# A change to a kernel

A Trainium2 kernel in raw Bass. Each change is traced through the code before it is run; then its result is given, and at the end why.

## The inputs

From the reference program:

~~~python
kernel_name = 'mk_flamingo_gated_d4_seqx_r4_f0add8'
~~~

The reference program's inputs, by name, type and shape:

~~~text
x: float32 [8, 256, 256]
ctx_768: float32 [8, 77, 192]
mask_BxS_bf1: bool [8, 256]
mask_BxS2_bf1: bool [8, 77]
g_xattn: float32 [4]
g_ffn: float32 [4]
L0_xattn_Wq: float32 [256, 128]
L0_xattn_Wk: float32 [192, 128]
L0_xattn_Wv: float32 [192, 256]
L0_xattn_W_film_in: float32 [256, 512]
L0_xattn_b_film_in: float32 [512]
L0_xattn_W_film_out: float32 [256, 512]
L0_xattn_b_film_out: float32 [512]
L0_xattn_g_norm_in: float32 [256]
L0_xattn_b_norm_in: float32 [256]
L0_xattn_g_norm_out: float32 [256]
L0_xattn_b_norm_out: float32 [256]
L0_xattn_g_ffn: float32 [256]
L0_xattn_b_ffn: float32 [256]
L0_xattn_W1: float32 [256, 1024]
L0_xattn_b1: float32 [1024]
L0_xattn_W2: float32 [1024, 256]
L0_xattn_b2: float32 [256]
L0_xattn_log_dt: float32 [256]
L0_xattn_A_re: float32 [256, 64]
L0_xattn_A_im: float32 [256, 64]
L0_xattn_C_re: float32 [256, 64]
L0_xattn_C_im: float32 [256, 64]
L0_xattn_D_skip: float32 [256]
L0_xattn_mod_gate: float32 []
L0_ffn_w_router: float32 [256, 8]
L0_ffn_w1: float32 [8, 256, 1024]
L0_ffn_b1: float32 [8, 1024]
L0_ffn_w2: float32 [8, 1024, 256]
L0_ffn_b2: float32 [8, 256]
L1_xattn_w_q: float32 [256, 1024]
L1_xattn_w_k: float32 [192, 1024]
L1_xattn_w_v: float32 [192, 1024]
L1_xattn_w_out: float32 [1024, 256]
L1_xattn_b_out: float32 [256]
L1_ffn_W1: float32 [8, 256, 1024]
L1_ffn_b1: float32 [8, 1024]
L1_ffn_W2: float32 [8, 1024, 256]
L1_ffn_b2: float32 [8, 256]
L1_ffn_Wr: float32 [256, 8]
L1_ffn_br: float32 [8]
L2_xattn_Wq: float32 [256, 1024]
L2_xattn_Wk: float32 [192, 1024]
L2_xattn_Wv: float32 [192, 1024]
L2_xattn_Wout: float32 [1024, 256]
L2_xattn_bout: float32 [256]
L2_ffn_router_w: float32 [8, 256]
L2_ffn_gate_w: float32 [8, 704, 256]
L2_ffn_up_w: float32 [8, 704, 256]
L2_ffn_down_w: float32 [8, 256, 704]
L3_xattn_Wq: float32 [256, 512]
L3_xattn_Wk: float32 [192, 512]
L3_xattn_Wv: float32 [192, 512]
L3_xattn_Wo: float32 [512, 256]
L3_xattn_bo: float32 [256]
L3_ffn_Wg: float32 [16, 256]
L3_ffn_We_gate: float32 [16, 128, 256]
L3_ffn_We_up: float32 [16, 128, 256]
L3_ffn_We_down: float32 [16, 256, 128]
L3_ffn_Ws_gate: float32 [512, 256]
L3_ffn_Ws_up: float32 [512, 256]
L3_ffn_Ws_down: float32 [256, 512]
L3_ffn_Wsg: float32 [1, 256]
~~~

## The kernel

This version passes the check below. Parts that the changes do not touch are left out, as marked.

~~~python
import math
from contextlib import ExitStack
import concourse.bass as bass
from concourse import mybir
F32 = mybir.dt.float32
F16 = mybir.dt.float16
U32 = mybir.dt.uint32
U8 = mybir.dt.uint8
ALU = mybir.AluOpType
ACT = mybir.ActivationFunctionType
X = mybir.AxisListType.X
P = 128
B, S, D = 8, 256, 256
# ... lines 14 to 26 left out
SIN_SCALE = -6.2831850
# ... lines 28 to 38 left out
C_TRI, C_IOTA, C_K16, C_MASK, C_PH, C_PHR, C_REV, C_SPARE, NCST = 128, 256, 272, 288, 296, 300, 304, 432, 464
# ... lines 40 to 45 left out
def build(nc, a, out):
    ctx = ExitStack()
    with ctx:
# ... lines 49 to 69 left out
        cst = sb("consts", [P, NCST])
        ident, iota = cst[:, 0:P], cst[:, C_IOTA:C_IOTA + 16]
# ... lines 72 to 81 left out
        dsk = sb("skip", [P, D // 8])
# ... lines 83 to 86 left out
        arena = sb("arena", [P, ARENA])
        ps = ctx.enter_context(nc.psum_tensor("ps", [P, 8, 512], F32))
# ... lines 89 to 94 left out
        class Area:
            def __init__(self, at=0):
                self.at = at
            def f32(self, *dims):
# ... lines 99 to 102 left out
                return shaped(v, dims)
            def f16(self, *dims):
# ... lines 105 to 108 left out
                return shaped(v, dims)
        def shaped(v, dims):
            if len(dims) == 1:
                return v
            names = "abcde"[:len(dims)]
            return v.rearrange(f"p ({' '.join(names)}) -> p {' '.join(names)}",
                               **{n: d for n, d in zip(names, dims)})
        s_const = sem("const_loaded")
        s_x = sem("x_loaded")
        s_ang = sem("angles_ready")
        s_dft = sem("waves_ready")
# ... lines 120 to 130 left out
        s_end = [sem(f"stage_end_{e}") for e in ("pe", "act", "dve")]
# ... lines 132 to 141 left out
        def barrier(eng, me, stage):
            eng.drain().then_inc(s_end[me], 1)
            for s in s_end:
# ... lines 145 to 151 left out
        def bcast(v, n):
            return v.unsqueeze(1).to_broadcast([v.shape[0], n, v.shape[1]])
# ... lines 154 to 160 left out
        class Norm:
# ... lines 162 to 202 left out
            def act_stats(self, ts=slice(0, NT)):
                act.activation(sm[:, 7, 0:1], eps_t[:], ACT.Sqrt)
                act.wait_ge(self.var, self.rv + 1)
                act.activation(sm[:, 3, ts], sm[:, 2, ts], ACT.Sqrt, bias=eps_t[:, 0:1]).then_inc(self.std, 1)
# ... lines 207 to 218 left out
            def dve_tiles(self):
                if self.affine:
                    dve.wait_ge(kg.s_t, 2)
                    dve.tensor_copy(sm[:, 6, 0:2 * KD], ps[:, 7, 0::P])
                    dve.drain().then_inc(kg.s_k, 1)
# ... lines 224 to 231 left out
            def pe_tiles(self):
                if self.affine:
# ... lines 234 to 236 left out
                    m.then_inc(kg.s_t, 1)
# ... lines 238 to 252 left out
            def act_hi(self, p):
                act.wait_ge(self.full, self.rt + p + 1)
                if self.affine:
                    for c in range(KD):
                        m = act.activation(self.halves(p, 0)[:, c, :], self.bank(p)[:, c, :], ACT.Identity,
                                           scale=self.affine[0][:, c:c + 1], bias=self.affine[1][:, c:c + 1])
                else:
                    m = act.activation(self.halves(p, 0), self.bank(p), ACT.Copy)
                m.then_inc(self.hi, 1)
            def act_tiles(self):
                act.wait_ge(self.var, self.rv + 2)
                if self.affine:
                    act.wait_ge(kg.s_k, 9)
                for p in range(self.PAIRS):
                    t = 2 * p + 1
                    act.activation(self.keep[:, t, :], self.src[:, t, :], ACT.Identity, scale=rstd[:, t:t + 1],
                                   bias=sm[:, 5, t:t + 1]).then_inc(self.xa, 1)
# ... lines 270 to 302 left out
        class Route:
            def __init__(self, name, layer):
# ... lines 305 to 334 left out
                self.nt, self.base, self.cum = (ar.f32(ne) for _ in range(3))
# ... lines 336 to 341 left out
                self.cp88 = shaped(self.cmp.rearrange("p a b -> p (a b)")[:, 0:ne * ne], (ne, ne))
# ... lines 343 to 352 left out
            def owners(self, at, n, cum):
                nth = iota16[0:1, 0:n].unsqueeze(2).to_broadcast([1, n, self.ne])
                dve.tensor_tensor(self.cmp[0:1, at:at + n], bcast(cum[0:1], n), nth, ALU.is_le)
            def places(self, pos):
# ... lines 357 to 361 left out
                dve.scalar_tensor_tensor(self.bs, self.bq, -2.0, self.base, ALU.mult, ALU.add)
# ... lines 363 to 385 left out
            def tiles(self):
# ... lines 387 to 392 left out
                if layer == 1:
                    dve.tensor_reduce(den[:, 1:2], total, X, ALU.add)
# ... lines 395 to 408 left out
                dve.tensor_reduce(self.base, self.c88, X, ALU.add)
                dve.tensor_reduce(self.bp, self.cp88, X, ALU.add)
                dve.drain()
                dve.tensor_tensor(self.cum, self.base, self.nt, ALU.add)
                self.places(pos)
                dve.tensor_tensor(self.pr, self.oh, self.pos2.unsqueeze(2).to_broadcast([P, NT, 2, ne]), ALU.mult)
                dve.drain()
                dve.tensor_reduce(tef, self.cmp[0:1], X, ALU.add)
                dve.tensor_reduce(self.slot, self.pr, X, ALU.add)
# ... lines 418 to 441 left out
                for c in range(4):
                    n = slice(8 * c, 8 * c + 8)
                    hi, lo = (v[:, 4 * c:4 * c + 4, :].rearrange("p t k -> p (t k)").unsqueeze(2)
                              for v in (self.thi, self.tlo))
                    dve.tensor_tensor(self.oh_hi[:, n, :], bcast(iota16[:, 0:cols], 8),
                                      hi.to_broadcast([P, 8, cols]), ALU.is_equal)
                    dve.tensor_tensor(self.oh_lo[:, n, :], bcast(iota16[:], 8), lo.to_broadcast([P, 8, P]), ALU.is_equal)
                    dve.drain().then_inc(self.s_oh, 1)
            def lists(self):
                ne, cols = self.ne, self.cols_
                ids, w = ps[:, 6, 0:cols], wgt[:, :, 0:ne].unsqueeze(2).to_broadcast([P, NT, 2, ne])
                dve.tensor_tensor(self.oh, self.oh, w, ALU.mult)
                dve.drain()
                dve.tensor_reduce(self.w2, self.oh, X, ALU.add)
# ... lines 456 to 464 left out
                spare_rows = cst[:, C_TOK + NT:C_TOK + NT + 2]
# ... lines 466 to 477 left out
                for h, to in enumerate((self.oh_tok, self.oh_hi)):
                    wv = self.wh[:, h].rearrange("p t k -> p (t k)").unsqueeze(2).to_broadcast([P, 2 * NT, GATHERS])
# ... lines 480 to 492 left out
            def pe_part(self):
# ... lines 494 to 496 left out
                for t in range(NT - 1):
                    rest = NT - 1 - t
                    src = self.h[:, t:t + 1, 0:ne].to_broadcast([P, rest, ne])
# ... lines 500 to 518 left out
            def act_part(self):
                act.wait_ge(self.arg, self.layer + 1)
                act.activation(self.e[:, :, 0:self.E], self.e[:, :, 0:self.E], ACT.Exp).then_inc(self.ex, 1)
                for t in range(NT):
                    if t % 4 == 0:
                        act.wait_ge(self.s_oh, 4 * self.layer + t // 4 + 1)
                    m = act.activation(self.oh_tok[:, 2 * t:2 * t + 2, :], self.oh_hi[:, 2 * t:2 * t + 2, :], ACT.Copy,
                                       scale=tok1[:, t:t + 1])
                    if t % 4 == 3:
                        m.then_inc(self.s_tk, 1)
            def dve_part(self):
# ... lines 530 to 541 left out
                m1 = self.mx[:, :, 0:1].to_broadcast([P, NT, ne])
                m2 = self.mx[:, :, 1:2].to_broadcast([P, NT, ne])
# ... lines 544 to 555 left out
                else:
                    io = bcast(iota[:, 0:ne], NT)
                    dve.tensor_tensor(s, io, self.ixf[:, :, 0:1].to_broadcast([P, NT, ne]), ALU.is_equal)
                    dve.tensor_tensor(t2, io, self.ixf[:, :, 1:2].to_broadcast([P, NT, ne]), ALU.is_equal)
# ... lines 560 to 563 left out
                dve.tensor_tensor(self.oh, iota[:, 0:ne].unsqueeze(1).unsqueeze(1).to_broadcast([P, NT, 2, ne]),
                                  self.ixf[:].unsqueeze(3).to_broadcast([P, NT, 2, ne]), ALU.is_equal)
                if layer == 3:
                    dve.tensor_tensor(self.less, bcast(iota, 16), iota.unsqueeze(2).to_broadcast([P, 16, 16]), ALU.is_lt)
# ... lines 568 to 570 left out
                if layer == 2:
                    dve.tensor_reduce(den, e[:, :, 0:ne], X, ALU.add)
# ... lines 573 to 575 left out
                if layer != 2:
                    dve.tensor_reduce(den, s, X, ALU.add)
# ... lines 578 to 582 left out
                dve.tensor_tensor(wgt[:, :, 0:ne], s, den.unsqueeze(2).to_broadcast([P, NT, ne]), ALU.mult)
# ... lines 584 to 602 left out
        class Ffn:
# ... lines 604 to 668 left out
            def pe_part(self, span=(0, NCH)):
# ... lines 670 to 680 left out
                def unit_up(i0, off, c, j):
                    n = self.unit(i0, off, c, j)
                    m = self.cols[j]
                    bk = self.bank(j)
                    pe.wait_ge(self.s_h, n + 1)
                    for g in range(2 if self.gated else 1):
                        for k in range(KD):
                            last = mm3(ps[0:m, bk + g, :],
# ... lines 689 to 691 left out
                def unit_down(i0, off, c, j):
# ... lines 693 to 697 left out
                    first = self.each or j == 0
                    final = self.each or j == self.nh - 1
                    if first:
                        pe.wait_ge(self.s_yfree, (n - self.units if self.each else step) + 1)
                    for q in range(Q):
# ... lines 703 to 706 left out
                        if first and self.b2_row is not None:
                            b2 = ex.bias2(off) if ex else b2m[:, 0, :]
                            pe.matmul(o, ones[0:33, :], b2, start=True, stop=False)
                        last = mm3(o, lambda h: self.hh[0:m, r, h, q * P:(q + 1) * P],
                                   lambda h: down(off, h, m, j),
                                   first and self.b2_row is None, final)
# ... lines 713 to 724 left out
            def act_part(self, span=(0, NCH), ahead=nothing):
                def unit_up(i0, off, c, j):
                    n = self.unit(i0, off, c, j)
                    m, r, bk = self.cols[j], j % self.R, self.bank(j)
# ... lines 729 to 732 left out
                    if self.bias1 is not None:
                        kw["bias"] = self.experts.bias1(off, j) if self.experts else b1c[:, self.bias1 + j:self.bias1 + j + 1]
                    to = self.hf[0:m, r, :] if self.gated else ps[0:m, bk, :]
                    act.activation(to, ps[0:m, bk, :], self.fn, scale=INV, **kw)\
# ... lines 737 to 739 left out
                    act.activation(self.hh[0:m, r, 0, :], ps[0:m, bk + 1 if self.gated else bk, :], ACT.Copy)\
                        .then_inc(self.s_hhi, 1)
                self.schedule(act.Fori, unit_up, nothing, nothing, nothing, span)
            def dve_part(self, span=(0, NCH), behind=nothing, beside=nothing):
                def unit_up(i0, off, c, j):
                    n = self.unit(i0, off, c, j)
                    m, r, bk = self.cols[j], j % self.R, self.bank(j)
                    hf = ps[0:m, bk + 1 if self.gated else bk, :]
# ... lines 748 to 772 left out
        class Sorted:
            R, CR, LAG = 4, 4, 3
            def __init__(self, name, cols, act_fn, gated, route, before=None):
# ... lines 776 to 791 left out
                if before is None:
# ... lines 793 to 804 left out
                    self.s_st = [sem(name + f"_rows_added_{c}") for c in range(2)]
# ... lines 806 to 808 left out
                else:
# ... lines 810 to 812 left out
                    self.s_st, self.s_yf = before.s_st, before.s_yf
# ... lines 814 to 864 left out
            def added(self, eng):
                for t in (NTILE - 1, NTILE - 2):
                    eng.wait_ge(self.s_st[t % 2], self.moved(t))
            def sp_part(self, sp, hook):
                sp.wait_ge(s_end[2], self.norm.stage)
# ... lines 870 to 949 left out
        class SortedACT:
            def __init__(self, F):
                self.F, self.slot_weights = F, nothing
            def turn(self, t):
                F, n = self.F, KD * self.F.rows(t)
                act.wait_ge(F.s_tf, F.tiles + t + 1)
                act.activation(F.xe[:, t % 2, 0, 0:n], ps[:, 6 + t % 2, 0:n], ACT.Copy).then_inc(F.s_th, 1)
            def up(self, t, j):
# ... lines 958 to 960 left out
                if F.gated:
                    act.activation(F.hf[0:m, r, 0:w], F.up_out(t, j, 0), F.fn, scale=INV).then_inc(F.s_act, 1)
                    act.wait_ge(F.s_upfree, n - F.units + 1)
                else:
                    act.activation(F.up_out(t, j, 0), F.up_out(t, j, 0), F.fn, scale=INV, bias=F.bias1(t % 2, j))\
                        .then_inc(F.s_act, 1)
                    act.wait_ge(F.s_act, n + 1)
                act.activation(F.hh[0:m, r, 0, 0:w], F.up_out(t, j, 1 if F.gated else 0), ACT.Copy).then_inc(F.s_hhi, 1)
# ... lines 969 to 995 left out
        class SortedPool:
# ... lines 997 to 1024 left out
            def add(self, t):
# ... lines 1026 to 1031 left out
                else:
                    pool.wait_ge(F.s_st[1 - k], F.moved(t - 1))
                    pool.memset(spare[:, 62:63], 0.0).then_inc(F.s_yf, 1)
                for q, n in enumerate(tile_columns(t)):
                    pool.indirect_dma_start(xacc, bass.IndirectOffsetOnAxis(ap=F.route.to[:, n:n + 1], axis=0),
                                            F.ysb[:, k, q * D:(q + 1) * D], None, compute_op=ALU.add)\
                        .then_inc(F.s_st[k], 16)
# ... lines 1039 to 1042 left out
        class Sparse:
            R, LAG = 4, 2
            def __init__(self, route, prev, other, shared):
# ... lines 1046 to 1060 left out
                self.s_rows = prev.s_in + prev.s_st
# ... lines 1062 to 1079 left out
            def sp_part(self, sp):
# ... lines 1081 to 1088 left out
                first = 0
                for i, (s_, n) in enumerate(self.loads):
                    e = sp.value_load(self.route.te[0:1, n:n + 1], min_val=0, max_val=15)
                    if i >= 8:
                        before = self.loads[i - 8][0]
                        for old in range(first, before):
                            self.store(sp, old)
                        first = before
# ... lines 1097 to 1099 left out
                for s_ in range(first, STEPS3):
# ... lines 1101 to 1182 left out
            def act_turn(self, s_):
# ... lines 1184 to 1186 left out
                act.activation(self.xe[:, s_ % 2, 0, :], ps[:, 6 + s_ % 2, :], ACT.Copy).then_inc(self.s_th, 1)
            def act_up(self, s_):
# ... lines 1189 to 1191 left out
                act.activation(self.hf[:, r, :], ps[:, r, 0:2 * P], ACT.Silu, scale=INV).then_inc(self.s_act, 1)
                act.wait_ge(self.s_upfree, self.F0 + s_ + 1)
                act.wait_ge(self.s_hfree, self.U0 + s_ + 1 - self.R)
                act.activation(self.hh[:, r, 0, :], ps[:, r, 2 * P:4 * P], ACT.Copy).then_inc(self.s_hhi, 1)
            def act_y(self, s_):
# ... lines 1197 to 1200 left out
                act.activation(self.ysb[:, r].rearrange("p k d -> p (k d)"), ps[:, 4 + r, :], ACT.Copy).then_inc(self.s_y, 1)
# ... lines 1202 to 1224 left out
        class Attn:
            def __init__(self, name, jobq, jobk, inner, dh, layer, merged, before=None):
# ... lines 1227 to 1231 left out
                self.scale = dh ** -0.5
# ... lines 1233 to 1303 left out
            def plan(self):
                G_ = self.G
                if self.merged:
                    self.first = [("kv", 0, e) for e in range(2 * self.NC + 10)]
                else:
                    self.first = [("k", 0, e) for e in range(self.NC // 4)] + \
                                 [("v", 0, e) for e in range(self.inner // 512)]
                self.first += [("q", 0, e) for e in range(self.NC // 2)]
                self.lead = [e for e in self.first if e[0] != "q" and (e[0] != "kv" or e[2] < 2 * self.NC)]
# ... lines 1313 to 1324 left out
                for k, b, g in self.first + [e for x_ in bodies for e in x_] + self.tail:
# ... lines 1326 to 1334 left out
            def walk(self, fori, eng):
                on_act = isinstance(eng, AttnACT)
                bodies, tail = (self.bodies_act, self.tail_act) if on_act else (self.bodies, self.tail)
                for e in self.first[len(self.lead):]:
# ... lines 1339 to 1376 left out
            def kv_entries(self, i):
                r = []
                if self.merged:
                    for c in range(self.NC):
                        for half in range(2):
                            n0 = half * (GA // 2)
                            def fill(bk, c=c, n0=n0):
                                for k in range(KC):
                                    m = mm3(ps[:, bk, 0:GA // 2], lambda h: self.wk(h, k, c),
                                            lambda h: ctxs[:, h, k, n0:n0 + GA // 2], k == 0, k == KC - 1)
                                return m
                            r.append((fill, [(lambda bk: ps[:, bk, 0:GA // 2],
                                              lambda h, c=c, n0=n0: self.k[:, h, c, n0:n0 + GA // 2], 0.5 * INV)]))
                    for kc, rows in enumerate(self.kc):
                        for half in range(2):
                            def fill(bk, kc=kc, rows=rows, half=half):
                                for k in range(KC):
                                    m = mm3(ps[0:rows, bk, :], lambda h: ctxs[:, h, k, kc * P:kc * P + rows],
                                            lambda h: self.wv(h, k, half * 512, 512), k == 0, k == KC - 1)
                                return m
                            r.append((fill, [(lambda bk, rows=rows: ps[0:rows, bk, :],
# ... lines 1398 to 1400 left out
                for c0 in range(0, self.NC, 4):
                    def fill(bk, c0=c0):
                        for c in range(4):
                            for k in range(KC):
                                m = mm3(ps[:, bk, c * G:(c + 1) * G], lambda h: self.wk(h, k, c0 + c),
# ... lines 1406 to 1408 left out
                    for b in range(self.hpc):
                        r0 = b * self.dh
                        dr.append((lambda bk, r0=r0: ps[r0:r0 + self.dh, bk, 0:4 * G].rearrange("p (c g) -> p c g", c=4),
                                   lambda h, r0=r0, b=b, c0=c0: self.k[r0:r0 + self.dh, h, c0:c0 + 4, b * G:(b + 1) * G], INV))
                    r.append((fill, dr))
                for half in range(self.inner // 512):
                    def fill(bk, half=half):
                        for k in range(KC):
                            m = mm3(ps[0:G, bk, :], lambda h: ctxs[:, h, k, bass.ds(i * G, G)],
                                    lambda h: self.wv(h, k, half * 512, 512), k == 0, k == KC - 1)
                        return m
                    r.append((fill, [(lambda bk: ps[0:G, bk, :],
                                      lambda h, half=half: self.v[0:G, h, half * 512:(half + 1) * 512], INV)]))
                return r
            def q_entries(self, i):
                r = []
                for c0 in range(0, self.NC, 2):
                    def fill(bk, c0=c0):
                        for c in range(2):
                            for k in range(KD):
                                m = mm3(ps[:, bk, c * S:(c + 1) * S], lambda h: self.wq(h, k, c0 + c),
                                        lambda h: xT[:, h, k, bass.ds(i * S, S)], k == 0, k == KD - 1)
                        return m
                    r.append((fill, [(lambda bk: ps[:, bk, :],
                                      lambda h, c0=c0: self.q[:, h, c0:c0 + 2, :].rearrange("p c n -> p (c n)"),
                                      (-3.0 if self.merged else -1.0) * self.scale * INV)]))
                return r
        class AttnPE:
# ... lines 1437 to 1484 left out
            def pv(self, g, bk, k):
                A = self.A
                if A.merged:
                    at = 0 if k == "pvhalf" else S
                    for kc in range(5):
                        rows = A.kc[kc]
                        m = mm3(ps[:, bk, at:at + S], lambda h: A.v[0:rows, h, kc, g * P:(g + 1) * P],
                                lambda h: A.pT[0:rows, g % 2, h, kc, :], kc == 0, kc == 4)
                else:
                    for c in range(2):
                        for b in range(2):
                            hd = 2 * c + b
                            col = (4 * g + hd) * A.dh
                            m = mm3(ps[b * 64:(b + 1) * 64, bk, c * S:(c + 1) * S],
# ... lines 1499 to 1501 left out
        class AttnACT:
            def __init__(self, A):
                self.A = A
            def event(self, k, b, g, i):
                A = self.A
                T, U, r = b * A.G + g + i * A.G, b * A.G + g, g % 2
                if k in ("kv", "k", "v", "q", "pv"):
                    key = (k, b, g)
                    act.wait_ge(A.s_pf, A.u(key, i) + 1)
                    for view, dst, scale in A.entry(k, b, g, i)[1] if k != "pv" else [A.odrain(g)]:
                        m = act.activation(dst(0), view(A.bank(key)), ACT.Copy, scale=scale)
                    m.then_inc(A.s_ph, 1)
                elif k == "scores":
                    for t in range(2):
                        act.wait_ge(A.s_ar, 2 * T + t + 1)
                        if A.merged:
                            act.activation(A.pr[:, r, t, :].rearrange("p (a n) -> p a n", a=2),
                                           ps[:, 2 * t:2 * t + 2, 0:GA // 2], ACT.Exp,
                                           scale=-1.0, bias=A.mx[:, r, t, 0:1],
                                           accum_out=A.sm[:, r, t, 0:1])
                            act.drain().then_inc(A.s_ex, 1)
                        else:
                            for h in range(4):
                                m = act.activation(A.pr[:, r, t, h, :], ps[:, 2 * r + t, h * G:(h + 1) * G], ACT.Exp,
                                                   scale=-1.0, bias=A.mx[:, r, t, h:h + 1])
                            m.then_inc(A.s_ex, 1)
                elif k == "norm":
# ... lines 1529 to 1531 left out
                    if A.merged:
                        for t in range(2):
                            act.activation(A.hl[:, r, t, 0, 0:GA], A.pr[:, r, t, :], ACT.Copy, scale=A.sm[:, r, t, 1:2])\
                                .then_inc(A.s_hi, 1)
                    else:
                        act.activation(A.heads(r, 0), A.pr[:, r, :, :, :], ACT.Copy).then_inc(A.s_hi, 2)
        class AttnDVE:
            def __init__(self, A):
                self.A = A
            def event(self, k, b, g, i):
                A = self.A
                T, r = b * A.G + g + i * A.G, g % 2
                if k in ("kv", "k", "v", "q", "pv"):
                    key = (k, b, g)
                    dve.wait_ge(A.s_ph, A.high[key] + A.sh * i + 1)
                    for view, dst, scale in A.entry(k, b, g, i)[1] if k != "pv" else [A.odrain(g)]:
                        m = dve.scalar_tensor_tensor(dst(1), view(A.bank(key)), scale, dst(0), ALU.mult, ALU.subtract)
# ... lines 1549 to 1572 left out
            def maxima(self, T, g, r):
                A = self.A
                for t in range(2):
# ... lines 1576 to 1579 left out
                    else:
                        src = ps[:, 2 * r + t, 0:4 * G].rearrange("p (h k) -> p h k", h=4)
                        dve.tensor_reduce(A.mx[:, r, t, :], src, X, ALU.min).then_inc(A.s_ar, 1)
            def norm(self, T, r):
# ... lines 1584 to 1587 left out
                else:
                    dve.tensor_reduce(A.sm[:, r, :, :], A.pr[:, r, :, :, :], X, ALU.add)
# ... lines 1590 to 1592 left out
                    dve.tensor_tensor(A.pr[:, r].rearrange("p t h k -> p (t h) k"), A.pr[:, r].rearrange("p t h k -> p (t h) k"),
                                      A.sm[:, r].rearrange("p t h -> p (t h)").unsqueeze(2).to_broadcast([P, 8, G]),
# ... lines 1595 to 1613 left out
        def odrain(A):
            def f(g):
                c0 = g - 1 if A.merged else 2 * g
                return (lambda bk: ps[:, bk, :],
# ... lines 1618 to 1649 left out
                A.walk(act.Fori, AttnACT(A))
                barrier(act, 1, stage)
            def dve_part():
                if not A.merged:
                    dve.memset(A.hl[:].rearrange("p r t h (c n) -> p (r t h c) n", n=P)[:, :, G:P], 0.0)
                else:
                    dve.memset(A.hl[:].rearrange("p r t h n -> p (r t h) n")[:, :, GA:5 * P], 0.0)
                dve.tensor_scalar(sm[:, 4, 0:1], tg[:, A.layer:A.layer + 1], INV, None, ALU.mult)
                dve.drain()
                A.walk(dve.Fori, AttnDVE(A))
                barrier(dve, 2, stage)
            prog["pe"].append(pe_part)
            prog["act"].append(act_part)
            prog["dve"].append(dve_part)
        def small(n):
            return xT[:].rearrange("p a b c -> p (a b c)")[:, 2 * D * n:2 * D * (n + 1)].bitcast(F32)
        ARE, AIM, CRE, CIM, LDT = (small(n) for n in range(5))
        DT, IMC, T1, T2, T3, DCR, DCI, RE, T4, T5, T6 = (small(n) for n in range(5, 16))
        class KGen:
            def __init__(self):
                ar = Area()
                self.y = ar.f32(D, 16)
                self.e1 = ar.f32(D, 16)
# ... lines 1673 to 1679 stand in the diff
                self.s_k = sem("kgen_sums_ready")
                self.s_st = sem("kgen_rows_ready")
                self.s_kd = sem("kernel_in_dram")
            ACTS = [("T1", "T1", "tanh", 1.0 / 16), ("T1", "T1", "tanh", 0.5), ("T2", "T2", "sin", 0),
                    ("T3", "T3", "sin", 0)]
            def act_part(self):
                n = [0]
                def step(dst, src, fn, **kw):
                    n[0] += 1
                    act.wait_ge(self.s_d, n[0])
                    act.activation(dst, src, fn, **kw)
                    act.drain().then_inc(self.s_a, 1)
                def times(dst, src, fn, k):
                    for a_ in range(16):
                        act.activation(dst[:, :, a_], src, fn, scale=float(a_ * k))
                    act.drain().then_inc(self.s_a, 1)
                act.wait_ge(s_const, N_CONST)
                act.activation(tg[:], sc[:, 0:8], ACT.Tanh)
                step(T1, LDT, ACT.Tanh, scale=1.0 / 16)
                step(T1, RE, ACT.Tanh, scale=0.5)
                step(T2, T2, ACT.Sin, scale=SIN_SCALE)
                step(T3, T3, ACT.Sin, scale=SIN_SCALE)
                times(self.y, IMC, ACT.Copy, 1)
                times(self.e2, IMC, ACT.Copy, 16)
                times(self.w, RE, ACT.Exp, 1)
                n[0] = 4
                step(self.v, self.v, ACT.Sin, scale=SIN_SCALE, bias=cst[:, C_PHR:C_PHR + 1])
                step(self.e1, self.e1, ACT.Sin, scale=SIN_SCALE, bias=cst[:, C_PHR + 1:C_PHR + 2])
# ... lines 1708 to 1718 stand in the diff
                def tt(o, a_, b_, op):
                    dve.tensor_tensor(o, a_, b_, op)
                    dve.drain()
                def ts(o, a_, s1, s2, op0, op1):
                    dve.tensor_scalar(o, a_, s1, s2, op0, op1) if s2 is not None else dve.tensor_scalar(o, a_, s1, None, op0)
                    dve.drain()
                def ask(count=1):
                    dve.drain().then_inc(self.s_d, count)
                    n[0] += count
                    dve.wait_ge(self.s_a, n[0])
                def wrap(dst, y, ph):
                    ts(dst, y, ph, ROUND, ALU.add, ALU.add)
                    dve.scalar_tensor_tensor(dst, dst, ROUND, y, ALU.subtract, ALU.subtract)
                    dve.drain()
                dve.wait_ge(s_const, N_CONST)
                ask()
                ts(T2, T1, -1.0, 1.0, ALU.mult, ALU.add)
                ts(T3, T1, 1.0, None, ALU.add, None)
                dve.reciprocal(T2, T2)
                dve.drain()
                tt(T2, T2, T3, ALU.mult)
                for _ in range(3):
                    tt(T2, T2, T2, ALU.mult)
# ... lines 1742 to 1780 left out
                tt(T6, CIM, T2, ALU.mult)
                tt(DCI, DCI, T6, ALU.add)
                def ready():
                    dve.drain().then_inc(self.s_d, 1)
                dve.wait_ge(self.s_a, 5)
                wrap(self.v, self.y, cst[:, C_PH:C_PH + 1])
                ready()
                dve.wait_ge(self.s_a, 6)
                wrap(self.e1, self.e2, cst[:, C_PH + 1:C_PH + 2])
                ready()
                wrap(self.y, self.e2, cst[:, C_PH + 2:C_PH + 3])
                ready()
                dve.wait_ge(self.s_a, 8)
                tt(self.v, self.v, self.w, ALU.mult)
                ready()
                dve.wait_ge(self.s_a, 9)
                tt(self.e1, self.e1, DCR.unsqueeze(2).to_broadcast([P, D, 16]), ALU.mult)
                dve.wait_ge(self.s_a, 10)
                tt(self.y, self.y, DCI.unsqueeze(2).to_broadcast([P, D, 16]), ALU.mult)
                tt(self.e1, self.e1, self.y, ALU.add)
                dve.wait_ge(self.s_a, 11)
                dve.tensor_tensor(self.e1, self.e1, self.w, ALU.mult)
                dve.drain().then_inc(self.s_t, 1)
# ... lines 1804 to 1819 stand in the diff
                for g in range(D // 8):
                    l = self.e1[:, 8 * g:8 * g + 8, :].rearrange("p d a -> p (d a)")
                    r = self.v[:, 8 * g:8 * g + 8, :].rearrange("p d a -> p (d a)")
                    m = pe.matmul(ps[:, g // 4, (g % 4) * P:(g % 4 + 1) * P], l, r, start=True, stop=True)
# ... lines 1824 to 1833 stand in the diff
        y = L0.f32(NT, D)
        rows = L0.f32(NROW)
        spec0 = L0.at
        spec = L0.f32(2, 2, B, D)
        f0s = L0.f32(NT, D)
        f0w = f0s.rearrange("p t d -> p (t d)")
        base0 = f0w[:, 1536:2560].rearrange("p (t c f) -> p t c f", t=2, c=2)
        kd = f0w[:, 2560:3072].rearrange("p (t l) -> p t l", t=2)
        kt = f0w[:, 3072:3584].rearrange("p (t d) -> p t d", t=2)
        turns = f0w[:, 2560:3072].rearrange("p (t f) -> p t f", t=2)
        odd = f0w[:, 3584:3840]
        times_ = f0w[:, 3840:3844]
        quarter = f0w[:, 3844:3845]
        stw = stg[:].rearrange("p a h n -> p (a h n)").bitcast(F32)
        base = stw[:, 3072:4096].rearrange("p (t c f) -> p t c f", t=2, c=2)
        khat = stw[:, 2048:3072].rearrange("p (t c d) -> p t c d", t=2, c=2)
        prod = stw[:, 0:2048].rearrange("p (n t b d) -> p n t b d", n=2, t=2, b=2)
        H0, DH0, KTOP = 4, 32, 32
        def row(n, w=D):
            return rows[:, n * D:n * D + w]
        class Attn0:
            def __init__(self):
                ar = Area(ystart)
                self.q = ar.f16(2, S)
                self.k = ar.f16(2, H0 * G)
                self.v = ar.f16(2, D)
                self.s = ar.f32(2, H0, G)
                self.w = ar.f32(2, H0, G)
                self.m1 = ar.f32(2, H0, 8)
                self.m2 = ar.f32(2, H0, 8)
                self.nm = ar.f32(2, H0)
                self.den = ar.f32(2, H0)
                self.am = ar.f32(2, G)
                self.amT = ar.f16(2, S)
                self.mb = ar.f32(B, G)
                self.e = ar.f32(2, H0, G)
# ... lines 1870 to 1882 left out
                self.s_kl = sem("s4_kernel_loaded")
# ... lines 1884 to 1900 left out
            def pe_kernel(self):
                pe.wait_ge(s_dft, 1)
# ... lines 1903 to 1908 left out
                for ft in range(2):
                    for c in range(2):
                        for lt in range(2):
                            m = pe.matmul(ps[:, 5 + ft, c * D:(c + 1) * D], base0[:, lt, c, ft * P:(ft + 1) * P], kt[:, lt, :],
# ... lines 1913 to 1915 left out
            def pe_step(self, i, prev, rounds, nxt):
# ... lines 1917 to 1945 left out
                if prev:
                    pe.wait_ge(self.s_lo, 3 * q + 2)
                    pe.wait_ge(s_pst, film_steps[0])
                    for t in range(2):
                        for bank, at in ((self.FIN[t], 256), (self.FOUT[t], 1280)):
                            r0 = 2 * D * (at == 1280)
                            pe.matmul(ps[:, bank, :], ones[0:33, :], frow[0:33, r0:r0 + 2 * D], start=True, stop=False)
                            for k in range(KD):
                                m = mm3(ps[:, bank, :], lambda h: xT[:, h, k, bass.ds((i - 1) * S + t * P, P)],
                                        self.w0(at + k * 2 * D, 2 * D), False, k == KD - 1)
                        m.then_inc(self.s_ff, 1)
                    pe.wait_ge(self.s_x, 2 * i)
                    for ft in range(2):
                        pe.wait_ge(self.s_uc, 2 * (i - 1) + ft + 1)
                        for c in range(2):
                            for t in range(2):
                                m = pe.matmul(ps[:, 7, c * D:(c + 1) * D], base[:, t, c, ft * P:(ft + 1) * P], xn[:, 2 * t],
                                              start=t == 0, stop=t == 1)
                        m.then_inc(self.s_r, 1)
            def kblocks(self, h):
                return [(self.k[DH0 * b:DH0 * (b + 1), h, b * G:(b + 1) * G], ps[DH0 * b:DH0 * (b + 1), 0, 0:G])
                        for b in range(H0)]
            def act_part(self):
                act.wait_ge(kg.s_kd, 128)
# ... lines 1970 to 1975 stand in the diff
                for ft in range(2):
                    act.wait_ge(self.s_kp, 2 + ft)
                    act.activation(khat[:, ft].rearrange("p c d -> p (c d)"), ps[:, 5 + ft, :], ACT.Copy, scale=1.0 / NF)\
                        .then_inc(self.s_ka, 1)
            def act_step(self, i, prev, rounds, nxt):
                q = i + 1
                act.wait_ge(self.s_f, 3 * q + 1)
                if prev:
                    act.activation(self.amT[0:G, 0, :], ps[0:G, 4, 0:S], ACT.Copy)
                    m = act.activation(self.v[0:G, 0, :], ps[0:G, 4, S:S + D], ACT.Copy, scale=INV)
                if nxt:
                    for o, v in self.kblocks(0):
                        act.activation(o, v, ACT.Copy, scale=INV)
                    m = act.activation(self.q[:, 0, :], ps[:, 0, P:P + S], ACT.Copy, scale=INV)
                m.then_inc(self.s_hi, 1 if prev else 2)
                if rounds:
                    act.wait_ge(self.s_arg, i + 1)
                    for t in range(2):
                        for h in range(H0):
                            m = act.activation(self.e[:, t, h, :], self.s[:, t, h, :], ACT.Exp,
                                               scale=DH0 ** -0.5, bias=self.nm[:, t, h:h + 1])
                    m.then_inc(self.s_ex, 1)
                if not prev:
                    return
                for t in range(2):
                    n = 2 * (i - 1) + t
                    act.activation(xn[:, 2 * t], xtext[:, n, :], ACT.Identity, scale=rstd[:, bass.ds(n, 1)],
                                   bias=sm[:, 5, bass.ds(n, 1)]).then_inc(self.s_n, 1)
                act.wait_ge(self.s_f, 3 * q + 2)
                settled(act)
                act.activation(xT[:, 0, :, bass.ds((i - 1) * S, S)], shaped(ps[:, 5, :], (KD, S)), ACT.Copy)\
                    .then_inc(self.s_hi, 1)
                for t in range(2):
# ... lines 2009 to 2011 left out
                    act.activation(f0s[:, n, :], ps[:, self.FOUT[t], 0:D], ACT.Copy, scale=INV).then_inc(self.s_fr, 1)
                for ft in range(2):
                    act.wait_ge(self.s_r, 2 * (i - 1) + ft + 1)
                    settled(act)
                    act.activation(spec[:, :, ft, bass.ds(i - 1, 1), :], shaped(ps[:, 7, :], (2, 1, D)), ACT.Copy)\
                        .then_inc(self.s_uc, 1)
            def dve_part(self):
                dve.tensor_tensor(iota16[:].rearrange("p (a b) -> p a b", b=16),
                                  cst[:, C_K16:C_K16 + 8].unsqueeze(2).to_broadcast([P, 8, 16]),
                                  bcast(iota, 8), ALU.add)
                dve.tensor_tensor(less[:], bcast(iota[:, 0:8], 8), iota[:, 0:8].unsqueeze(2).to_broadcast([P, 8, 8]), ALU.is_lt)
                dve.tensor_scalar(tok1[:], cst[:, C_TOK:C_TOK + NT], 1.0, None, ALU.add)
# ... lines 2024 to 2033 left out
            def dve_step(self, i, prev, rounds, nxt):
                q = i + 1
                if rounds:
                    dve.wait_ge(self.s_f, 3 * q)
                    for t in range(2):
                        dve.tensor_tensor(self.s[:, t], shaped(ps[:, 2 + t, 0:H0 * G], (H0, G)),
                                          self.mb[:, bass.ds(i, 1), :].to_broadcast([P, H0, G]), ALU.add)
# ... lines 2041 to 2055 left out
                if prev:
                    dve.wait_ge(self.s_hi, 2 * q + 2)
                    dve.tensor_tensor(xT[:, 1, :, bass.ds((i - 1) * S, S)], shaped(ps[:, 5, :], (KD, S)),
# ... lines 2059 to 2069 left out
                if rounds:
                    dve.drain()
                    dve.tensor_reduce(self.den[:], self.e[:], X, ALU.add)
# ... lines 2073 to 2075 left out
                    dve.tensor_tensor(self.den[:], self.den[:],
                                      tmk[:, bass.ds(2 * i, 2)].unsqueeze(2).to_broadcast([P, 2, H0]), ALU.mult)
                if rounds:
                    dve.drain()
                    dve.tensor_tensor(self.e[:], self.e[:], self.den[:].unsqueeze(3).to_broadcast([P, 2, H0, G]), ALU.mult)
                    dve.drain()
                    dve.tensor_reduce(self.am[:], self.e[:].rearrange("p t h g -> p t g h"), X, ALU.add)\
# ... lines 2083 to 2106 left out
        class Conv:
# ... lines 2108 to 2113 left out
            def kernel(self, c):
                return khat[:, :, c, :].unsqueeze(2).to_broadcast([P, 2, 2, D])
            def pe_part(self):
                for p in range(self.PAIRS):
                    pe.wait_ge(self.s_uv, p + 1)
                    for t in range(2):
                        for ft in range(2):
                            for c in range(2):
                                m = pe.matmul(ps[:, 2 * p + t, :], base[:, ft, c, t * P:(t + 1) * P],
# ... lines 2123 to 2143 left out
            def close(self, p):
                for t in range(2):
                    at = slice(4 * p + t, 4 * p + 4, 2)
                    dve.wait_ge(self.s_y, 2 * p + t + 1)
                    dve.tensor_tensor(y[:, at, :], shaped(ps[:, 2 * p + t, :], (2, D)), f0s[:, at, :], ALU.mult)
# ... lines 2149 to 2164 left out
        kg = KGen()
        prog["dve"].append(kg.dve_part)
        prog["act"].append(kg.act_part)
        prog["pe"].append(kg.pe_part)
# ... lines 2169 to 2290 left out
        e2 = Sorted("moe2", cols2, ACT.Silu, True, route(2), before=e0)
        experts(e2)
# ... lines 2293 to 2303 left out
        e3 = Sparse(r3, e2, e1, f3)
# ... lines 2305 to 2324 left out
        class Piece:
            def __init__(self, src, rows_, n, job=None, at=0, first=False, last=False, dram=None):
                self.src, self.rows, self.n, self.job, self.at = src, rows_, n, job, at
                self.first, self.last, self.dram = first, last, dram
# ... lines 2329 to 2333 left out
        def job_pieces(job, parts):
            r = []
            for n, (src, rows_, at) in enumerate(parts):
                w = src.shape[1]
                r.append(Piece(src, rows_, w, job=job, at=at, first=n == 0, last=n == len(parts) - 1).number)
# ... lines 2339 to 2369 left out
        STREAM += [a2, e2]
        HOOKS[e2] = job_pieces(J_X3, [(a["wx3"], P, 0), (a["wx3c"], CP, 2048)]) + job_pieces(J_SH, halves("ws3"))
# ... lines 2372 to 2375 left out
        STORES = {e0: STREAM[STREAM.index(e0) - 1], e1: BESIDE[a1][-1], e2: BESIDE[a2][-1], e3: BESIDE[a3][-1]}
# ... lines 2377 to 2390 left out
        def pool_piece(pool):
            def split(n):
                p = pieces[n]
                pool.wait_ge(s_raw[n % 2], 16 * (n // 2 + 1))
                if n in gates:
                    pool.wait_ge(s_end[2], gates[n])
                if p.first and p.job >= 2:
# ... lines 2398 to 2408 left out
                blocks = [(c, min(c + 1024, p.n)) for c in range(0, p.n, 1024)]
# ... lines 2410 to 2421 left out
                for c0, c1 in blocks:
# ... lines 2423 to 2425 left out
                for c0, c1 in blocks:
                    pool.tensor_copy(to[:, 0, at + c0:at + c1], raw[0:height, n % 2, c0:c1])
                pool.drain()
                for c0, c1 in blocks:
# ... lines 2430 to 2444 left out
        def _(sp):
            sp.dma_start(cst[:], a["cst"]).then_inc(s_const, 16)
# ... lines 2447 to 2452 left out
            sp.dma_start(dsk[0:P:16, :], a["dskip"]).then_inc(s_const, 16)
# ... lines 2454 to 2476 left out
            def kernel_rows():
                sp.wait_ge(kg.s_kd, 128)
# ... lines 2479 to 2508 left out
            for s in s_end:
# ... lines 2510 to 2512 left out
        def _(pool):
            start_carrier(pool)
            pool.memset(dsk[:], 0.0).then_inc(s_zero, 1)
# ... lines 2516 to 2521 left out
            pool.memset(frow[:], 0.0)
            pool.wait_ge(s_const, N_CONST)
            pool.tensor_copy(tri[:], cst[:, C_TRI:C_TRI + P])
            def angles():
                for k in range(16):
                    pool.tensor_scalar(odd[:, 16 * k:16 * k + 16], iota, 2.0, 32.0 * k + 1.0, ALU.mult, ALU.add)
                tok = cst[:, C_TOK:C_TOK + 2]
                pool.tensor_scalar(times_[:, 0:2], tok, 2.0 / (8 * NF), 1.0 / (8 * NF), ALU.mult, ALU.add)
                pool.tensor_scalar(times_[:, 2:4], tok, 1.0 / (4 * NF), 0.0, ALU.mult, ALU.add)
                pool.memset(quarter, -0.25 * SIN_SCALE)
                pool.drain()
                for n, table in enumerate((base, base0)):
                    for t in range(2):
                        pool.tensor_scalar(turns[:, t, :], odd, times_[:, 2 * n + t:2 * n + t + 1], 1.0, ALU.mult, ALU.mult)
                    pool.drain()
                    for c in range(2):
                        pool.tensor_scalar(table[:, :, c, :], turns, 0.25 * (1 - c), ROUND, ALU.add, ALU.add)
                    pool.drain()
                    for c in range(2):
                        pool.tensor_scalar(table[:, :, c, :], table[:, :, c, :], -ROUND, 0.0, ALU.add, ALU.add)
                    pool.drain()
                    for c in range(2):
# ... lines 2544 to 2550 stand in the diff
                n_step[0] += 1
                i.then_inc(s_pst, 1)
                pool.wait_ge(s_pst, n_step[0])
            ch = [ctxs[:, h].rearrange("p k n -> p (k n)") for h in range(2)]
            step(pool.tensor_copy(ch[0], ctxr))
            pool.tensor_tensor(ch[1], ctxr, ch[0], ALU.subtract)
            step(pool.tensor_scalar(rwr, rwr, WSCALE, 1.0, ALU.mult, ALU.mult))
            step(pool.tensor_copy(rws[:, 0], rwr))
            pool.tensor_tensor(rws[:, 1], rwr, rws[:, 0], ALU.subtract)
            step(pool.tensor_scalar(b2r, b2r, WSCALE, 1.0, ALU.mult, ALU.mult))
            step(pool.tensor_copy(b2s[:, 0], b2r))
            pool.tensor_tensor(b2s[:, 1], b2r, b2s[:, 0], ALU.subtract)
            pool.drain().then_inc(s_cdone, 1)
            def film_rows():
                gin, bin_, fi, fo = frr[:, 0:D], frr[:, D:2 * D], frr[:, 2 * D:4 * D], frr[:, 4 * D:6 * D]
                step(pool.tensor_scalar(frr[:, 2 * D:6 * D], frr[:, 2 * D:6 * D], sc[0:33, 8:9], 1.0, ALU.mult, ALU.mult))
                step(pool.tensor_scalar(fi[:, 0:D], fi[:, 0:D], 1.0, 1.0, ALU.mult, ALU.add))
                pool.tensor_scalar(fo[:, 0:D], fo[:, 0:D], 1.0, 1.0, ALU.mult, ALU.add)
                step(pool.tensor_tensor(bin_, bin_, fi[:, 0:D], ALU.mult))
                pool.tensor_tensor(fi[:, D:2 * D], fi[:, D:2 * D], bin_, ALU.add)
                step(pool.tensor_tensor(fi[:, 0:D], fi[:, 0:D], gin, ALU.mult))
                step(pool.tensor_scalar(frr[:, 2 * D:6 * D], frr[:, 2 * D:6 * D], WSCALE, 1.0, ALU.mult, ALU.mult))
                for r in (0, 32):
                    step(pool.tensor_copy(frow[r:r + 1], frr[r:r + 1, 2 * D:6 * D]))
# ... lines 2575 to 2586 stand in the diff
                elif isinstance(step_, Sorted):
                    SortedPool(step_, pool).run(lambda t: t - 3 in HOOKS[step_] and split(HOOKS[step_][t - 3]))
                else:
                    split(step_)
        @block.tensor
        def _(_pe):
            start_carrier(pe)
            for part in prog["pe"]:
                part()
        @block.scalar
        def _(_act):
            start_carrier(act)
            for part in prog["act"]:
                part()
        @block.vector
        def _(_dve):
            for part in prog["dve"]:
                part()
def kernel(**inputs):
    import numpy as np
    import concourse.bacc as bacc
    from concourse.bass_utils import run_bass_kernel_spmd as run
# ... lines 2609 to 2615 left out
    cst = np.zeros((P, NCST), np.float32)
    r = np.arange(P)
    cst[:, 0:P] = np.eye(P)
    cst[:, C_TRI:C_TRI + P] = r[:, None] < r[None, :]
    cst[:, C_IOTA:C_IOTA + 16] = np.arange(16)
    cst[:, C_K16:C_K16 + 16] = 16 * np.arange(16)
    cst[:, C_MASK:C_MASK + 8] = (r[:, None] // 16) == np.arange(8)
    cst[:, C_REV:C_REV + P] = np.eye(P)[::-1]
    cst[:, C_SPARE:C_SPARE + 2 * NT] = DROPPED + P * np.arange(2 * NT) + r[:, None]
    ph = np.where(r[:, None] < 64, [[0.25, 0.25, 0.5]], [[0.5, 0.0, 0.25]])
    cst[:, C_PH:C_PH + 3] = ph
    cst[:, C_PHR:C_PHR + 3] = ph * -SIN_SCALE
    a = {"cst": cst}
# ... lines 2629 to 2668 left out
~~~

## The check

Each version is built for the chip and then run in the instruction-level simulator with its race detector on. The run must end, and the outputs must be finite and agree with the reference within bounds. A version can fail by a data race, a semaphore race, a deadlock, NaN or inf, wrong values, a read of memory that it has not written, or a refusal by the build. The simulator fills memory that was never written with NaN and refuses most reads of bytes that still belong to an earlier tile.

## Change 1, to the kernel above

~~~diff
--- before.py
+++ after.py
@@ -1673,7 +1673,7 @@
                 self.e2 = ar.f32(D, 16)
                 self.v = ar.f32(D, 16)
                 self.w = ar.f32(D, 16)
-                self.kk = self.w[:, 0:32, :]
+                self.sums = self.w.rearrange("p a b -> p (a b)")
                 self.s_d = sem("kgen_dve")
                 self.s_a = sem("kgen_act")
                 self.s_t = sem("kgen_tables_ready")
@@ -1708,11 +1708,6 @@
                 step(self.y, self.y, ACT.Sin, scale=SIN_SCALE, bias=cst[:, C_PHR + 2:C_PHR + 3])
                 act.wait_ge(self.s_d, 8)
                 times(self.w, RE, ACT.Exp, 16)
-                act.wait_ge(s_ang, 1)
-                for table in (base, base0):
-                    act.activation(table[:, :, 0, :], table[:, :, 0, :], ACT.Sin, scale=SIN_SCALE, bias=quarter)
-                    act.activation(table[:, :, 1, :], table[:, :, 1, :], ACT.Sin, scale=SIN_SCALE)
-                act.drain().then_inc(s_dft, 1)
                 self.store()
             def dve_part(self):
                 n = [0]
@@ -1804,16 +1799,9 @@
                 dve.wait_ge(s_x, 16)
                 for t in range(NT):
                     dve.bn_stats(st6[:, t, :], x[:, t, :])
-                for bk in range(8):
-                    dve.wait_ge(self.s_k, bk + 1)
-                    m = self.e2.rearrange("p a b -> p (a b)")[:, 512 * (bk % 4):512 * (bk % 4 + 1)]
-                    m4 = shaped(m, (4, 8, 16))
-                    mask = cst[:, C_MASK:C_MASK + 8].unsqueeze(1).unsqueeze(3).to_broadcast([P, 4, 8, 16])
-                    dve.tensor_tensor(m4, shaped(ps[:, bk, :], (4, 8, 16)), mask, ALU.mult)
-                    dve.drain()
-                    dve.tensor_reduce(self.kk[:, 4 * bk:4 * bk + 4, :], m4.rearrange("p g d b -> p g b d"), X, ALU.add)
-                dve.drain()
-                dve.tensor_tensor(self.kk[:, :, 0], self.kk[:, :, 0], dsk[:], ALU.add)
+                dve.wait_ge(self.s_st, 1)
+                first = self.sums.rearrange("p (g e b) -> p g e b", e=8, b=16)[:, :, :, 0]
+                dve.tensor_tensor(first, first, dsk[:].unsqueeze(2).to_broadcast([P, D // 8, 8]), ALU.add)
                 dve.drain().then_inc(self.s_st, 1)
             def pe_part(self):
                 pe.wait_ge(self.s_t, 1)
@@ -1824,10 +1812,15 @@
                     if g % 4 == 3:
                         m.then_inc(self.s_k, 1)
             def store(self):
-                act.wait_ge(self.s_st, 1)
+                for bk in range(8):
+                    act.wait_ge(self.s_k, bk + 1)
+                    act.activation(self.sums[:, 512 * bk:512 * (bk + 1)], ps[:, bk, :], ACT.Copy)
+                act.drain().then_inc(self.s_st, 1)
+                act.wait_ge(self.s_st, 2)
+                blocks = self.sums.rearrange("p (g e b) -> p g e b", e=8, b=16)
                 for e in range(8):
                     act.dma_start(kdram.rearrange("(g e) (a b) -> e a g b", e=8, b=16)[e],
-                                  self.kk[16 * e:16 * e + 16]).then_inc(self.s_kd, 16)
+                                  blocks[16 * e:16 * e + 16, :, e, :]).then_inc(self.s_kd, 16)
         L0 = Area()
         xtext = L0.f32(NT, D)
         ystart = L0.at
@@ -1970,6 +1963,11 @@
                 act.wait_ge(self.s_z, 1)
                 self.walk(act.Fori, self.act_step, self.act_kernel)
             def act_kernel(self):
+                act.wait_ge(s_ang, 1)
+                for table in (base, base0):
+                    act.activation(table[:, :, 0, :], table[:, :, 0, :], ACT.Sin, scale=SIN_SCALE, bias=quarter)
+                    act.activation(table[:, :, 1, :], table[:, :, 1, :], ACT.Sin, scale=SIN_SCALE)
+                act.drain().then_inc(s_dft, 1)
                 act.wait_ge(self.s_kp, 1)
                 act.activation(kt.rearrange("p t d -> p (t d)"), ps[:, 7, :], ACT.Copy).then_inc(self.s_ka, 1)
                 act.wait_ge(s_wdb, 128)
@@ -2544,7 +2542,6 @@
                         pool.tensor_tensor(table[:, :, c, :], table[:, :, c, :], turns, ALU.subtract)
                     pool.drain()
                 pool.drain().then_inc(s_ang, 1)
-            angles()
             pool.wait_ge(s_tmp, N_TMP)
             n_step = [0]
             def step(i):
@@ -2575,12 +2572,13 @@
                 step(pool.tensor_tensor(frow[32:33], frr[32:33, 2 * D:6 * D], frow[32:33], ALU.subtract))
                 film_steps.append(n_step[0])
             split = pool_piece(pool)
+            pool.wait_ge(kg.s_t, 1)
             for step_ in STREAM:
                 if step_ is e3:
                     e3.pool_part(pool)
                 elif step_ == "film rows":
-                    pool.wait_ge(s_end[2], 1)
                     film_rows()
+                    angles()
                 elif isinstance(step_, Attn):
                     for n in BESIDE[step_]:
                         split(n)
~~~

### Trace

1. Hunks in order.
 - `self.kk` (512 floats of `w`) becomes `self.sums`, all 4096 floats of `w`.
 - `kg.act_part` loses the wait on `s_ang`, the four Sin calls on `base`/`base0` and the increment of `s_dft`.
 - `kg.dve_part` loses the mask and reduce over PSUM banks 0 to 7. It now waits `s_st` >= 1, adds `dsk` and raises `s_st` again.
 - `store` copies banks 0 to 7 on ScalarE, raises `s_st`, waits for 2 and sends eight DMAs from `blocks`.
 - `Attn0.act_kernel` gains the `s_ang` wait, the Sin calls and `s_dft`.
 - Pool loses its early `angles()`, gains `pool.wait_ge(kg.s_t, 1)`, drops the `s_end[2]` wait and calls `angles()` after `film_rows()`.

2. Shapes. Each bank holds 4 groups of 128 columns, and 8 banks give 32 x 8 x 16 = 4096 floats, which matches `(g e b)`. The first copy writes 0:512, the fifth 2048:2560, the last 3584:4096. For g = 0, partition 16e+a and column 16e+b are the wanted diagonal block. `blocks[16*e:16*e+16, :, e, :]` is [16, 32, 16], the same as `kdram...[e]` in order a, g, b. At e = 0 partitions 0 to 15 leave, at e = 4 partitions 64 to 79, at e = 7 partitions 112 to 127. Dim 0 alone steps partitions, and the 16 floats of b are contiguous.

3. Skip term. `first` is [P, 32, 8] and `dsk` broadcasts from [P, 32] to [P, 32, 8]. Only partitions 0:P:16 carry nonzero `dsk`, so the term lands at a = 0, b = 0. It is also added to off-diagonal blocks, which are never stored. The result equals the old masked sum plus skip.

4. Does the copy overwrite `w` while it is being read? VectorE's last read is `tensor_tensor(self.e1, self.e1, self.w, ...)`, followed by `drain().then_inc(self.s_t, 1)`. PE waits for `s_t` >= 1, matmuls, and raises `s_k`. ScalarE waits for `s_k`, so the write comes after that read.

5. `s_st` counts. ScalarE makes it 1 after a drain, and VectorE waits for 1, adds, drains and makes it 2. ScalarE then waits for 2 before any DMA. VectorE cannot raise it before ScalarE does, so neither wait is ambiguous. All PSUM reads are complete at `s_st` = 1, and VectorE cannot leave `kg.dve_part` earlier, so later work gated on VectorE still follows those reads. PE writes each bank once here, and bank bk is read only after its fourth matmul.

6. ScalarE reads fp32 PSUM and writes fp32 SBUF, which is legal. The VectorE add has SBUF operands only. DMA reads SBUF, never PSUM.

7. Pool's `kg.s_t` >= 1 is met by VectorE's one increment. The later PE increments in `Norm.pe_tiles` come in subsequent parts and cannot be the first. Pool does not feed the `kg` path through `s_ang` any more, so no cycle appears there. `act_kernel` now needs `s_ang`, hence the splits before "film rows". The position of that entry and its gates are left out. In the old code PE already needed `film_steps[0]` inside `Attn0`, so those steps had to finish during that stage. Whether that point follows `act_kernel` is not shown, so a cycle cannot be derived.

8. Removed `s_end[2]` >= 1 before `film_rows`. It works in place on `frr` and writes `frow`. The definition of `frr` is left out, so no alias can be asserted. `frow` is read by PE only after `s_pst`.

9. What did the removed ScalarE wait on `s_ang` also order? In the old code the chain was `angles()` -> `s_ang` -> ScalarE Sin -> `store()` -> `kg.s_kd` = 128. Everything waiting for `kg.s_kd` was therefore after all of `angles()`. That chain is now cut: `store()` depends on `s_k` and `s_st` only.

10. Who uses the scratch of `angles()`? `turns = f0w[:, 2560:3072]`, and `kd = f0w[:, 2560:3072]` is the same 512 floats. `kt` at 3072:3584 is written by ScalarE after its own `s_ang` wait, so that one is ordered. `odd` at 3584:3840 and `times_` lie past it. `base0` at 1536:2560 ends before `kd`.

11. Who fills `kd`? `kernel_rows()` on SP begins `sp.wait_ge(kg.s_kd, 128)`, and `s_kl` is named "s4_kernel_loaded". The destination line is left out, but `kd` has the [P, 2, 256] layout of the 256 x 256 kernel stored in `kdram`, and no printed line writes it otherwise. The printed gate, `kg.s_kd`, no longer implies `s_ang`.

12. Run the times. At `kg.s_t` = 1 Pool starts the stream: splits, then some twelve film steps, then `angles()` with sixteen tensor_scalar calls into `odd`, writes to `turns` for `base`, again for `base0`, and `subtract` reads of `turns`. From the same `s_t`, PE does 32 matmuls, ScalarE eight 512-wide copies, VectorE sixteen `bn_stats` and one add, then the eight DMAs go. `kg.s_kd` can reach 128 while Pool is still splitting or in `angles()`. SP then writes the kernel rows into the bytes that Pool writes and reads as `turns`. If Pool comes later, the kernel rows are replaced by phase numbers; if it overlaps, the tables are damaged.

13. Could PE's `pe.wait_ge(s_dft, 1)` close it? It orders PE's reading after the tables, but not the DMA's write against Pool. SP's further waits and the place where `kernel_rows` is called are left out. Only an unseen wait there, or a call behind a raw-buffer wait that Pool meets after `angles()`, could order the pair. The old code needed neither.

14. `base` in `stg`: splits before "film rows" could not have used those bytes, since the old early tables had to survive them. Splits after it still follow `angles()` on Pool. `base0` sits beyond `w`, or the old early `angles()` would have collided with the `w` writes, so the full-width `sums` is not hit.

15. Weighing. The block extraction, `s_st` and PSUM handling hold. The fault expected first is the unordered pair on `f0w[:, 2560:3072]`: SP's kernel load into `kd` against Pool's use of `turns`. Wrong values would come behind it. The doubt is the hidden part of SP's program.

Verdict before the run: it fails with a data race (chance of passing: 33 in 100).

### Result

The version failed with a data race.

~~~text
RaceCondition: Single-core race (core 0)
WRITE(arena) without proper synchronization with prior op WRITE(arena) that updates s4_kernel_loaded to 16, but this WRITE only waited on s4_kernel_loaded >= 0. The prior op is SDMA packets on HWDGE queue of SP (qSPDynamicHW) engines 0,1,2,3,4,5,6,7,8,9,10,11,12,13,14,15 (#33 on engine 0).
Prior Instruction I-92 :  SP DMACopy wait:S[kernel_in_dram]>=128 out=[dt.float32@arena_set+21504:[[23400, 128], [256, 2], [1, 256]]] in=[dt.float32@s4_kernel_set:[[256, 128], [32768, 2], [1, 256]]] queue=qSPDynamicHW mode=Copy oob_is_err=True cce_op=AluOpType.bypass single_packet=False ant_dge_precooked=True  update:S[s4_kernel_loaded]+=16
Current Instruction I-3192 :  PL TensorScalarPtr out=[dt.float32@arena_set+21504:[[23400, 128], [1, 256]]] in=[dt.float32@arena_set+22528:[[23400, 128], [1, 256]], dt.float32@arena_set+22784:[[23400, 128], [1, 1]], 1] op0=AluOpType.mult reverse0=False op1=AluOpType.mult reverse1=False apply_transpose=False is_tensor_scalar_addr=False is_scalar_tensor_tensor=False is_tensor_tensor_scan=False negate_second_output=False 
~~~

## Trying a fix

Step 11 found this pair. The prior write, I-92, is SP's load at arena+21504 after `kernel_in_dram` >= 128; the current one, I-3192, is Pool's `turns` write there, with `s4_kernel_loaded` waited only to 0. The repair must separate the two: `kt`'s bytes are ordered after `s_ang` already.

~~~diff
--- before.py
+++ after.py
@@ -1834,5 +1834,5 @@
         kd = f0w[:, 2560:3072].rearrange("p (t l) -> p t l", t=2)
         kt = f0w[:, 3072:3584].rearrange("p (t d) -> p t d", t=2)
-        turns = f0w[:, 2560:3072].rearrange("p (t f) -> p t f", t=2)
+        turns = f0w[:, 3072:3584].rearrange("p (t f) -> p t f", t=2)
         odd = f0w[:, 3584:3840]
         times_ = f0w[:, 3840:3844]
~~~

`turns` keeps its 512 floats and ends where `odd` begins, past `w` and `base0`. ScalarE writes `kt` only after `s_ang`, so Pool's last read of `turns` comes first, and SP's load meets no Pool access. No wait or count is added, hence no new cycle. The risks are a left-out user of those bytes, and a second race hidden behind the first, over `base` in `stg` or the dropped `s_end[2]` wait. Chance of passing: 77 in 100.

The patched version passed the check.

The run confirms that the race is gone under the check; the patched version was not run on a chip. The patch cures the fault: `kd` and `turns` share no bytes, and no wait is added. It gives up no part of the change. The left-out user of `kt`'s bytes and the second race that the forecast feared met no fault.

## Why change 1 failed

Two accesses to the same bytes, at least one of them a write, must be ordered; between Pool's instructions and a DMA that SP issues, that takes a semaphore chain. The message reports that this order is missing. The Trainium skill's DMA page adds that only the full completion count shows that data has landed. Before the change, ScalarE's `act.wait_ge(s_ang, 1)` ahead of `self.store()` gave one such chain, and Pool ran `angles()` early, ahead of `pool.wait_ge(s_tmp, N_TMP)` and `s_cdone`; the change moved the wait into `act_kernel`, off the path to `kg.s_kd`, and `angles()` behind `film_rows()`. A chip could be harmed too (not run): `turns` overwrites the kernel rows, or the load damages the tables.

The trace in hindsight. The verdict was right. Steps 9 to 12 decided it. Step 12 is false in one count, "some twelve film steps": `film_rows` runs 8 `step(...)` calls (one printed call runs twice in a loop), or 10 compute instructions with the two outside `step`; nothing turns on it.

Step 11 inferred SP's destination from a left-out line; I-92 confirms it. Step 13 left open an unseen ordering; the message shows none. The cycle doubt of step 7, the `frr` doubt of step 8 and the `stg` inference of step 14 also rested on left-out lines; the patched version keeps that code and met no fault there under the check.

To carry over. When a wait is moved or removed, list every later access that it ordered indirectly, DMA transfers included, and compare the bytes that each reads or writes with those of the work that the wait stood behind, scratch included. Here two names over one slice of `f0w` were safe while Pool ran `angles()` early and `s_ang` stood before `store()`.
